# A change to a kernel

A Trainium2 kernel in raw Bass. Each change is traced through the code before it is run; then its result is given, and at the end why.

## The inputs

From the reference program:

~~~python
kernel_name = 'mk_cond_seq_d1_seqx_r4_3995c1'
~~~

The reference program's inputs, by name, type and shape:

~~~text
x: float32 [8, 512, 256]
cond_2048: float32 [8, 512]
mask_BxS_ff1: float32 [8, 512]
L0_cond_norm_w: float32 [256]
L0_cond_norm_b: float32 [256]
L0_cond_q_w: float32 [256, 256]
L0_cond_q_b: float32 [256]
L0_cond_k_w: float32 [256, 256]
L0_cond_k_b: float32 [256]
L0_cond_v_w: float32 [256, 256]
L0_cond_v_b: float32 [256]
L0_cond_emb_w: float32 [512, 512]
L0_cond_emb_b: float32 [512]
L0_cond_sb_norm_w: float32 [256]
L0_cond_sb_norm_b: float32 [256]
L0_cond_out_w: float32 [256, 256]
L0_cond_out_b: float32 [256]
~~~

## The kernel

This version passes the check below. Parts that the changes do not touch are left out, as marked.

~~~python
from contextlib import ExitStack
import concourse.bass as bass
from concourse import mybir
F32 = mybir.dt.float32
BF16 = mybir.dt.bfloat16
ALU = mybir.AluOpType
ACT = mybir.ActivationFunctionType
AXIS_X = mybir.AxisListType.X
P = 128
B, T, D = 8, 512, 256
HEADS = 16
HD = D // HEADS
# ... lines 13 to 15 left out
CH = T // P
KD = D // P
KE = TE // P
GH = 4
NG = HEADS // GH
GC = GH * HD
STEPS = NG * CH
UNITS = STEPS * GH
MAX_LEAD = 6
PAIRS = GH // 2
P_SLOTS = 4
ST_BANKS = 2
PARTS = 3
# ... lines 29 to 34 left out
VW = 32
X_DMAS = 2
QK_DMAS = 2 * KD + 2
V_DMAS = 2
EMB_DMAS = 9
# ... lines 40 to 76 stand in the diff
            (4, 0): 3, (4, 1): 3, (5, 0): 3, (6, 0): 3}
WARM_LAST = 18
WARM_TAIL = 5
def work_at(table, b, step):
    if step not in table or not job_exists(table[step][0], b, table[step][2]):
        return None
    kind, i, db = table[step][0:3]
    return (kind, i, b + db) + table[step][3:]
def of_loop(b, first, middle, last):
# ... lines 86 to 91 stand in the diff
    return work_at(of_loop(b, FIRST_JOBS, JOBS, LAST_JOBS), b, step)
# ... lines 93 to 99 stand in the diff
    i = TURNS.get(step)
    if i is None or not exists(b + i // NG):
        return None
    return i % NG, b + i // NG
def exists(batch):
    return not isinstance(batch, int) or 0 <= batch < B
def job_exists(kind, b, db):
    if isinstance(b, int) and b == B and kind in ("hturn", "outp"):
        return False
    return exists(b + db)
def wait(engine, semaphore, count):
    if not isinstance(count, int) or count > 0:
        engine.wait_ge(semaphore, count)
def wait_apart(engine, met, semaphore, count):
    if not isinstance(count, int):
        engine.wait_ge(met, 1)
    wait(engine, semaphore, count)
def attention_layer(nc, x, cond, mask, norm_w, norm_b, q_w, q_b, k_w, k_b, v_w, v_b,
                    emb_w, emb_b, sb_w, sb_b, out_w, out_b, out):
    with ExitStack() as ctx:
# ... lines 120 to 125 left out
        w_qk = sb("w_qk", [P, KD, NG, 2 * GC])
        w_v = sb("w_v", [P, KD, D])
        w_o = sb("w_o", [P, KD, D])
        w_e = sb("w_e", [P, KE, 2 * D])
# ... lines 130 to 135 left out
        vb_row = sb("vb_row", [P, D])
        ob_row = sb("ob_row", [P, D])
# ... lines 138 to 155 left out
        x_in = sb("x_in", [P, CH, D])
# ... lines 157 to 162 left out
        x_norm = sb("x_norm", [P, CH, D])
        x_norm_t = sb("x_norm_t", [P, KD, T])
# ... lines 165 to 171 left out
        v_plain = sb("v_plain", [P, CH, D])
# ... lines 173 to 177 left out
        y = sb("y", [P, CH, D])
# ... lines 179 to 184 left out
        y_norm = sb("y_norm", [P, CH, D])
        h_tanh = sb("h_tanh", [P, KD, T])
        h_lin = sb("h_lin", [P, KD, T])
        h_t = sb("h_t", [P, KD, T])
        x_res = sb("x_res", [P, CH, D])
        out_sb = sb("out_sb", [P, CH, D])
# ... lines 191 to 194 left out
        qk_dram = nc.dram_tensor("qk_dram", (NG, COPIES, HD, 2 * GH, T), BF16, kind="Internal").ap()
        mask_dram = nc.dram_tensor("mask_dram", (B, PARTS, T), BF16, kind="Internal").ap()
# ... lines 197 to 216 left out
        mask_col_ready = sem("mask_col_ready")
# ... lines 218 to 220 left out
        emb_ready = sem("emb_ready")
# ... lines 222 to 235 left out
        turned = {k: sem(f"{k}_done") for k in ("proj", "yturn", "cturn", "xturn", "hturn", "outp", "vproj")}
# ... lines 237 to 244 left out
        xt_ready = sem("xt_ready")
        v_plain_ready = sem("v_plain_ready")
# ... lines 247 to 270 left out
        def emptied(kind, i, batch):
            if kind == "proj":
                return full_ready, NG * batch + i + 1
            if kind == "yturn":
                return y_ready, NG * batch + i + 1
            of = {"xturn": xt_ready, "vproj": v_plain_ready, "hturn": h_lin_ready, "outp": out_ready}[kind]
            return of, 2 * batch + i + 1
        first_ps = {("xturn", 0): job_ps[:, :], ("xturn", 1): mx_ps[0][:, 0, :], ("proj", 0): mx_ps[0][:, 1, :],
                    ("vproj", 0): mx_ps[1][:, 0, :], ("proj", 1): mx_ps[1][:, 1, :], ("vproj", 1): job_ps[:, :],
                    ("proj", 2): st_ps[0][:, :], ("proj", 3): job_ps[:, :]}
        def job_bank(kind, i, b):
# ... lines 282 to 295 stand in the diff
            for b in (-1, 0, 1):
                body(b)
            with engine.Fori(2, stop) as b:
                body(b)
            for b in range(stop, B + 1):
                body(b)
# ... lines 302 to 306 left out
        def in_prologue(batch, i):
            return isinstance(batch, int) and batch == 0 and i < NG - 1
        def last_body(b):
            return isinstance(b, int) and b == B
        def copies(i, side, own, rest):
            heads = slice(side * GH + PAIRS * own, side * GH + PAIRS * (own + 1))
            of = qk_dram[i, rest:rest + PARTS, :, heads, :].rearrange("s l h t -> l s (h t)")
            return of if side == 0 else of[:, ::-1]
# ... lines 315 to 321 left out
        def fill_halves(engine, i, halves, n):
            engine.wait_ge(copies_saved, 16 * PARTS * (n + 1))
            for half in halves:
                fill_rows(engine, i, half, half)
            engine.wait_ge(rest_saved, 16 * (n + 1))
            for half in halves:
# ... lines 328 to 332 left out
        def _(pe):
            def keep_warm(ps, count):
                for _ in range(count):
                    pe.matmul(ps[:, :], warm_in[:, 0:P], warm_in[:, :], start=True, stop=True)
# ... lines 337 to 340 left out
            for c in range(CH):
                mm = pe.transpose(st_ps[0][:, c * B:(c + 1) * B], mask_in[:, c * P:(c + 1) * P], ident[0:B, 0:B])
            mm.then_inc(mask_turned, 1)
            keep_warm(pv_ps, WARM_MASK)
            def turn_cond():
                pe.wait_ge(silu_ready, 1)
                for k in range(KE):
                    mm = pe.transpose(st_ps[1][:, k * B:(k + 1) * B], cond_silu[:, k * P:(k + 1) * P], ident[0:B, 0:B])
                mm.then_inc(cond_turned, 1)
            def embedding(m):
# ... lines 351 to 358 stand in the diff
                                   start=(k == 0), stop=(k == KE - 1))
                mm.then_inc(emb_ready, 1)
            def max_quad(b, t):
                ahead = t + MAX_LEAD
                mb, step = (b, ahead) if ahead < STEPS else (b + 1, ahead - STEPS)
                if not exists(mb):
                    return
                g, c = step // CH, step % CH
                if c == 0:
                    pe.wait_ge(own_filled[g], OWN_DMAS * 16 * (mb + 1))
                first = isinstance(mb, int) and mb == 0
                for j in range(PAIRS):
                    if first and step == 0:
                        if j == 0:
                            pe.wait_ge(xt_ready, KD)
                            pe.wait_ge(cond_ready, 1)
                        else:
                            pe.wait_ge(v_plain_ready, 1)
                        pe.wait_ge(part0_ready, j + 1)
                    wait(pe, max_done, PAIRS * (STEPS * mb + step - 1) + j + 1)
                    if j == 0 and side_at(b, t - 1):
                        wait(pe, *emptied(*side_at(b, t - 1)))
# ... lines 381 to 388 left out
                    if first:
                        keep_warm(pv_ps, WARM_MAX.get((step, j), 0))
# ... lines 391 to 396 left out
            def st_unit(b, t, h):
                if not exists(b):
                    return
                g, c = t // CH, t % CH
                if c == 0 and h == 0:
                    pe.wait_ge(rest_filled[g], REST_DMAS * 16 * (b + 1))
                    pe.wait_ge(max_filled[g], 2 * 16 * (b + 1))
                    if isinstance(b, int) and b == 0 and g == 0:
# ... lines 405 to 407 left out
                if wide(b, t) and t > WIDE_STEP:
                    pe.wait_ge(exp_done, UNITS * b + u - GH + 1)
                elif wide(b, t) and h >= ST_BANKS:
                    pe.wait_ge(max_done, PAIRS * STEPS * B)
                    pe.wait_ge(max_split, NG * B)
                else:
                    wait(pe, exp_done, UNITS * b + u - ST_BANKS + 1)
# ... lines 415 to 421 stand in the diff
                if c == 0:
                    pe.wait_ge(v_ready, NG * b + g + 1)
                    wait(pe, yt_ready, NG * b + g)
                pe.wait_ge(exp_done, UNITS * b + GH * (t + 1))
                for h in range(GH):
                    mm = pe.matmul(pv_ps[VW * h:VW * (h + 1), :], v_rows[:, c, g * GH + h, :], probs[:, t % P_SLOTS, h, :],
                                   start=(c == 0), stop=(c == CH - 1), tile_position=(0, VW * h), skip_group_check=True)
                mm.then_inc(pv_done, 1)
            def last_rows():
                keep_warm(st_ps[0], WARM_LAST)
                for half in range(2):
                    pe.wait_ge(last_norm[half], 2)
                    for k in range(KD):
                        for c in range(2):
                            mm = pe.transpose(last_ps[half][k][:, c * P:(c + 1) * P],
                                              y_norm[:, 2 * half + c, k * P:(k + 1) * P], ident[:, :])
                        mm.then_inc(last_turned, 1)
                keep_warm(st_ps[0], WARM_TAIL)
                for half in range(2):
                    pe.wait_ge(last_h, half + 1)
                    for c in range(2):
                        tok = (2 * half + c) * P
                        for k in range(KD):
                            mm = pe.matmul(last_out[half][:, c * D:(c + 1) * D], h_t[:, k, tok:tok + P], w_o[:, k, :],
                                           start=(k == 0), stop=(k == KD - 1))
                    mm.then_inc(turned["outp"], 1)
            def turn_x(ps, i, d):
                pe.wait_ge(x_norm_ready, CH * (d + 1))
                for c in range(CH):
                    mm = pe.transpose(ps[:, c * P:(c + 1) * P], x_norm[:, c, i * P:(i + 1) * P], ident[:, :])
                return mm
# ... lines 453 to 459 stand in the diff
                if isinstance(b, int) and (b, t - 1) in EMBEDDING:
                    pe.wait_ge(setup_chain, 6 + EMBEDDING[b, t - 1] + 1)
                if kind == "proj":
# ... lines 463 to 490 stand in the diff
                    return
                kind, i, d = side_at(b, t)
                ps = mx_ps[0][:, 0, :]
                if isinstance(b, int):
                    for back in range(t - 1, t - STEPS, -1):
                        if side_at(b, back):
                            wait(pe, *emptied(*side_at(b, back)))
                            break
                ahead = t + MAX_LEAD
                mb, step = (b, ahead) if ahead < STEPS else (b + 1, ahead - STEPS)
                if not exists(mb):
                    mb, step = B - 1, STEPS - 1
                pe.wait_ge(max_done, PAIRS * (STEPS * mb + step) + 1)
                if kind == "yturn":
                    pe.wait_ge(yt_ready, NG * d + i + 1)
                    for c in range(CH):
                        mm = pe.transpose(ps[:, c * P:(c + 1) * P], y_t[:, c * P:(c + 1) * P], ident[:, :])
                elif kind == "xturn":
                    mm = turn_x(ps, i, d)
                else:
                    pe.wait_ge(y_norm_ready, CH * (d + 1))
                    for c in range(CH):
                        mm = pe.transpose(ps[:, c * P:(c + 1) * P], y_norm[:, c, i * P:(i + 1) * P], ident[:, :])
                mm.then_inc(turned[kind], 1)
            def body(b):
                for t in range(STEPS):
                    st_unit(b, t, 0)
                    st_unit(b, t, 1)
                    max_turn(b, t)
# ... lines 520 to 526 stand in the diff
                        st_unit(b, t, 3)
                    job(t, b)
                    side(t, b)
                    if isinstance(b, int) and b == -1 and t == TURN_STEP:
                        turn_cond()
                    if isinstance(b, int) and (b, t) in EMBEDDING:
                        embedding(EMBEDDING[b, t])
                    if isinstance(b, int) and b == -1 and t in WARM_FIRST:
# ... lines 535 to 541 stand in the diff
            act.activation(cond_tanh[:, :], cond_in[:, :], ACT.Tanh, scale=0.5).then_inc(tanh_ready, 1)
            act.wait_ge(norm_loaded, 2 * 16)
            def exp_unit(b, t, h):
                if not exists(b):
                    return
                u = GH * t + h
                if h == 0:
                    wait(act, pv_done, STEPS * b + t - P_SLOTS + 1)
# ... lines 550 to 556 stand in the diff
                if kind == "proj" and half == 1:
                    if not in_prologue(d, i):
                        return
                    if 0 < i:
                        fill_half(i - 1)
                    wait(act, copies_saved, 16 * PARTS * (NG * d + i))
                    act.activation(qk_parts[:, 0, :], ps, ACT.Identity,
                                   bias=qkb_col[:, i:i + 1]).then_inc(part0_ready, 1)
                elif half == 1:
                    return
                elif kind == "proj":
                    act.wait_ge(turned["proj"], NG * d + i + 1)
                    wait(act, rest_ready, NG * d + i)
                    act.activation(qk_full[:, :], ps, ACT.Identity, bias=qkb_col[:, i:i + 1]).then_inc(full_ready, 1)
                elif kind == "xturn":
                    read_xturn(ps, i, d)
                elif kind == "vproj":
                    act.wait_ge(turned["vproj"], 2 * d + i + 1)
                    wait(act, v_biased_ready, NG * d)
                    act.copy(v_plain[:, 2 * i:2 * i + 2, :], ps.rearrange("p (c f) -> p c f", f=D)
                             ).then_inc(v_plain_ready, 1)
            def read_xturn(ps, i, d):
                act.wait_ge(turned["xturn"], KD * d + i + 1)
                wait(act, turned["proj"], NG * d)
                act.activation(x_norm_t[:, i, :], ps, ACT.Identity, bias=nb_col[:, i:i + 1],
                               scale=nw_col[:, i:i + 1]).then_inc(xt_ready, 1)
            def read_side(b, t):
                if not side_at(b, t):
                    return
                kind, i, d = side_at(b, t)
                if kind == "xturn":
                    read_xturn(mx_ps[0][:, 0, :], i, d)
                elif kind == "hturn":
                    act.wait_ge(turned["hturn"], KD * d + i + 1)
# ... lines 591 to 594 left out
            def tanh_of_h(b, t):
                of = of_loop(b, {}, TANH, LAST_TANH)
                if t not in of or not side_at(b, of[t]):
                    return
                _, i, d = side_at(b, of[t])
# ... lines 600 to 609 left out
            def load_embedding(n):
                with nc.allow_non_contiguous_dma(reason="small vectors, once"):
                    loads = [(w_e[:, k, :], emb_w[k * P:(k + 1) * P, :]) for k in range(KE)]
                    loads += [(sbw_col[:, :], sb_w.rearrange("(k p) -> p k", p=P)),
                              (sbb_col[:, :], sb_b.rearrange("(k p) -> p k", p=P)),
                              (eb_col[:, :], emb_b.rearrange("(k p) -> p k", p=P)),
                              (ob_row[:, :], out_b.rearrange("(a n) -> a n", a=1).broadcast_to((P, D))),
                              (w_o[:, :, :], out_w.rearrange("(k p) n -> p k n", p=P))]
                    assert len(loads) == len(EMBEDDING_LOADS) == EMB_DMAS
                    dst, src = loads[n]
                    act.dma_start(dst, src).then_inc(emb_loaded, 16)
            def yt_copy(b, t):
                n = t // CH - 1
                b, g = (b, n) if n >= 0 else (b - 1, NG - 1)
                if not exists(b):
                    return
                act.wait_ge(pv_done, STEPS * b + CH * (g + 1))
                wait(act, turned["yturn"], NG * b + g)
                act.copy(y_t[:, :], pv_ps[:, :]).then_inc(yt_ready, 1)
            def body(b):
                for t in range(STEPS):
                    exp_unit(b, t, 0)
                    exp_unit(b, t, 1)
                    read_job(b, t - 1, 1)
# ... lines 634 to 636 left out
                    if isinstance(b, int) and b == 0 and t in EMBEDDING_LOADS:
                        load_embedding(EMBEDDING_LOADS.index(t))
                    exp_unit(b, t, 2)
                    exp_unit(b, t, 3)
                    read_job(b, t, 0)
                    read_side(b, t)
                if isinstance(b, int) and b == -1:
# ... lines 644 to 646 left out
            def last_rows():
                act.wait_ge(mod_ready, B)
                act.wait_ge(h_ready, KD * (B - 1))
                for half in range(2):
                    at = half * 2 * P
                    for k in range(KD):
                        act.wait_ge(last_turned, KD * half + k + 1)
                        if k == 1:
# ... lines 655 to 661 stand in the diff
            dve.memset(k_rows[0:HALF + P // 4, 0:NG // 2, :, :].bitcast(F32), TWO_ONES).then_inc(k_preset, 1)
            def mask_rows():
                dve.wait_ge(mask_loaded, 16)
                dve.tensor_scalar(mask_bias[:, :], mask_in[:, :], -1.0, MASKED, ALU.add, ALU.mult).then_inc(setup_chain, 1)
                dve.wait_ge(setup_chain, 1)
# ... lines 667 to 676 left out
                dve.tensor_copy(mask_col[:, :, :], st_ps[0][:, 0:CH * B].rearrange("p (c b) -> p c b", b=B)
                                ).then_inc(mask_col_ready, 1)
# ... lines 679 to 683 left out
                dve.tensor_scalar(cond_silu[:, :], cond_tanh[:, :], 0.5, None, ALU.mult).then_inc(silu_ready, 1)
            def first_parts():
                dve.wait_ge(part0_ready, 1)
                dve.tensor_tensor(qk_rest[:, :], qk_full[:, :], qk_parts[:, 0, :], ALU.subtract).then_inc(rest_ready, 1)
                dve.wait_ge(rest_ready, 1)
# ... lines 689 to 697 stand in the diff
                dve.wait_ge(setup_chain, 6 + 2 * KD)
                for k in range(KD):
                    dve.tensor_scalar(mod_full[:, 0, k, :], emb_t[:, k, :], sbw_col[:, k:k + 1], None, ALU.mult)
                    dve.scalar_tensor_tensor(mod_full[:, 1, k, :], emb_t[:, k, :], sbb_col[:, k:k + 1], emb_t[:, KD + k, :],
                                             ALU.mult, ALU.add).then_inc(setup_chain, 1)
                dve.wait_ge(setup_chain, 6 + 3 * KD)
                dve.tensor_scalar(mod_half[:, :, :, :], mod_full[:, :, :, :], 0.5, None, ALU.mult).then_inc(setup_done, 1)
            def max_pair(b, t, j):
                ahead = t + MAX_LEAD
                mb, step = (b, ahead) if ahead < STEPS else (b + 1, ahead - STEPS)
                if not exists(mb):
                    return
                g, c = step // CH, step % CH
                if c == 0 and j == 0:
                    wait(dve, turned["cturn"], NG * mb + g - 1)
                dve.wait_ge(max_ready, 2 * (PAIRS * (STEPS * mb + step) + j + 1))
# ... lines 714 to 730 left out
            def split_max(b, t):
                if not turn_at(b, t):
                    return
                i, d = turn_at(b, t)
                ps, n = mx_ps[1][0:GH * CH, 0, 0:P], NG * d + i
                dve.wait_ge(turned["cturn"], n + 1)
                if not isinstance(d, int) or n >= 2:
                    lap, slot = (d, i - 2) if i >= 2 else (d - 1, i - 2 + NG)
                    dve.wait_ge(max_filled[slot], 2 * 16 * (lap + 1))
                dve.tensor_copy(max_parts[:, i % 2, 0, :], ps).then_inc(split_chain, 1)
# ... lines 741 to 747 stand in the diff
                    dve.wait_ge(turned["yturn"], NG * d + i + 1)
                    wait(dve, y_ready, NG * d + i)
                    dve.reciprocal(y_recip[:, :, :], by_head[:, :, :, HD]).then_inc(recip_ready, 1)
                    dve.wait_ge(recip_ready, NG * d + i + 1)
                    wait(dve, y_norm_ready, CH * d)
                    dve.tensor_tensor(y[:, :, i * GC:(i + 1) * GC].rearrange("p c (h l) -> p c h l", l=HD),
# ... lines 754 to 760 stand in the diff
                    wait(dve, out_saved, 2 * 16 * d)
                    dve.tensor_tensor(out_sb[:, 2 * i:2 * i + 2, :], job_ps[:, :].rearrange("p (c f) -> p c f", f=D),
                                      x_res[:, 2 * i:2 * i + 2, :], ALU.add).then_inc(out_ready, 1)
            def late_job(b, t, place):
                if not late_at(b, t, place):
                    return
                kind, i, d = late_at(b, t, place)
                if kind == "proj":
# ... lines 769 to 772 left out
                elif kind == "hturn":
                    dve.wait_ge(h_tanh_ready, KD * d + i + 1)
                    wait(dve, turned["outp"], 2 * d)
                    dve.scalar_tensor_tensor(h_t[:, i, :], h_tanh[:, i, :], 1.0, h_lin[:, i, :], ALU.add, ALU.mult
# ... lines 777 to 793 left out
            def stats_at(b, t, place):
                first = isinstance(b, int) and b == -1
                if exists(b + 2) and not first:
                    for at in X_STAT.get((t, place), ()):
# ... lines 798 to 801 left out
                if exists(b - 1) and not last_body(b):
                    for at in Y_STAT.get((t, place), ()):
                        y_stat(b - 1, at)
            def last_stats(part):
                dve.wait_ge(y_ready, NG * (B - 1) + NG - 1 + part)
                first, stop = ((0, D - GC), (D - GC, D))[part]
                for c in range(CH):
                    dve.bn_stats(y_last_stats[:, c, part, :], y[:, c, first:stop]).then_inc(y_bn, 1)
            def last_rows():
# ... lines 811 to 819 left out
                dve.wait_ge(turned["hturn"], KD * (B - 1))
# ... lines 821 to 825 left out
                dve.wait_ge(turned["outp"], 2 * (B - 1))
                for half in range(2):
# ... lines 828 to 836 left out
                    dve.scalar_tensor_tensor(h_t[:, :, at:at + 2 * P], h_tanh[:, :, at:at + 2 * P], 1.0,
# ... lines 838 to 840 left out
                for half in range(2):
                    dve.wait_ge(turned["outp"], 2 * (B - 1) + half + 1)
                    dve.tensor_tensor(out_sb[:, 2 * half:2 * half + 2, :], last_out[half][:, :].rearrange("p (c f) -> p c f", f=D),
                                      x_res[:, 2 * half:2 * half + 2, :], ALU.add).then_inc(out_ready, 1)
            def body(b):
                if isinstance(b, int) and b == -1:
                    for at in range(CH + 1):
                        x_stat(0, at)
                    half_norm(x_in, x_norm, x_negmean, x_rstd, x_rstd_ready, x_norm_ready, 0)
                    mask_rows()
                    dve.memset(k_rows[0:HALF + P // 4, NG // 2:NG, :, :].bitcast(F32), TWO_ONES).then_inc(k_preset, 1)
# ... lines 852 to 870 stand in the diff
                        dve.tensor_copy(cond_t[:, :, :], st_ps[1][:, 0:KE * B].rearrange("p (k b) -> p k b", b=B)).then_inc(cond_ready, 1)
                    if last_body(b) and 0 < t < 3:
                        last_stats(t - 1)
                if last_body(b):
                    last_rows()
            run(dve, body, B - 2)
        @block.gpsimd
        def _(pool):
# ... lines 879 to 918 left out
            def take_rest(b, i, db):
                if not exists(b + db):
                    return
                n = NG * (b + db) + i
                if not in_prologue(b + db, i):
                    pool.wait_ge(full_ready, n + 1)
                    wait(pool, copies_saved, 16 * PARTS * n)
                    pool.tensor_tensor(qk_parts[:, 0, :], qk_full[:, :], zero[:, :].broadcast_to((P, T)), ALU.add
                                       ).then_inc(part0_ready, 1)
                pool.wait_ge(part0_ready, n + 1)
                wait(pool, part1_ready, n)
                wait(pool, part2_ready, n)
                pool.tensor_tensor(qk_rest[:, :], qk_full[:, :], qk_parts[:, 0, :], ALU.subtract).then_inc(rest_ready, 1)
            def take_part2(b, i, db):
                if not exists(b + db):
                    return
                n = NG * (b + db) + i
                pool.wait_ge(part1_ready, n + 1)
                wait(pool, rest_saved, 16 * n)
                pool.tensor_tensor(qk_parts[:, 2, :], qk_rest[:, :], qk_parts[:, 1, :], ALU.subtract).then_inc(part2_ready, 1)
            def values(b, g):
                if not exists(b):
                    return
                n = NG * b + g
                pool.wait_ge(v_plain_ready, 2 * (b + 1))
# ... lines 944 to 948 left out
                wait(pool, pv_done, STEPS * (b - 1) + CH * (g + 1))
# ... lines 950 to 953 left out
            def x_norms(d, chunks):
                wait(pool, turned["xturn"], KD * d)
                root(x_vareps, x_rstd, x_stat_ready, x_rstd_ready, d)
                scale(x_in, x_norm, x_negmean, x_rstd, x_rstd_ready, x_norm_ready, d, chunks)
            def body(b):
                if isinstance(b, int) and b == -1:
                    x_norms(0, 1)
                    presets()
                take_rest(b, 3, 0)
                take_part2(b, 3, 0)
                values(b, 3)
                if exists(b + 1):
                    if isinstance(b, int) and b == -1:
                        pool.wait_ge(mask_col_ready, 1)
                    wait_apart(pool, consts_ready, v_ready, NG * (b + 1))
                    pool.tensor_copy(mask_now[:, :], mask_col[:, :, bass.ds(b + 1, 1)].rearrange("p c b -> p (c b)")
                                     ).then_inc(now_ready, 1)
                if exists(b - 1):
                    if not last_body(b):
# ... lines 973 to 987 stand in the diff
                                       ob_row[:, :].unsqueeze(1).broadcast_to((P, CH, D)), ALU.add).then_inc(res_ready, 1)
                if last_body(b):
                    last_norms()
                take_rest(b, 1, 1)
                take_part2(b, 1, 1)
                if isinstance(b, int) and b == -1:
                    preset_v()
                if exists(b + 1):
# ... lines 996 to 1006 stand in the diff
            def load_x(d):
                for c in range(X_DMAS):
                    sp.dma_start(x_in[:, 2 * c:2 * c + 2, :], batch_of(x_dram, d)[:, 2 * c:2 * c + 2, :]).then_inc(x_loaded, 16)
            load_x(0)
            with nc.allow_non_contiguous_dma(reason="small vectors, once"):
# ... lines 1012 to 1015 left out
                loads = [(w_qk[:, k, :, n * GC:(n + 1) * GC], w[k * P:(k + 1) * P, :].rearrange("p (g c) -> p g c", c=GC))
# ... lines 1017 to 1022 left out
                sp.dma_start(w_v[:, :, :], v_w.rearrange("(k p) n -> p k n", p=P)).then_inc(v_loaded, 16)
                sp.dma_start(vb_row[:, :], v_b.rearrange("(a n) -> a n", a=1).broadcast_to((P, D))).then_inc(v_loaded, 16)
# ... lines 1025 to 1027 left out
            sp.dma_start(mask_dram[:, :, :], mask_parts[:, :, :]).then_inc(mask_saved, 16)
            def spread(b, i, db):
                d, n = b + db, NG * (b + db) + i
                def save(copy, part, ready):
                    sp.wait_ge(ready, n + 1)
# ... lines 1033 to 1045 stand in the diff
                        sp.wait_ge(k_preset, 1)
                    if first and i == 2:
                        sp.wait_ge(k_preset, 2)
                        sp.wait_ge(q_preset, 6)
                    for half in range(2):
# ... lines 1051 to 1053 left out
                if exists(d):
                    fill_halves(sp, i, range(1 if first and i < 2 else 2), n)
            def place_max(b, i):
                if not turn_at(b, TURN_OF[i]):
                    return
                g, d = turn_at(b, TURN_OF[i])
                sp.wait_ge(max_split, NG * d + g + 1)
                for part in range(1 if isinstance(d, int) and d == 0 and g == 0 else 2):
                    sp.dma_start(max_row(g, part), max_parts[:, g % 2, part:part + 1, :]).then_inc(max_filled[g], 16)
            def save_out(d, i):
                wait_apart(sp, maskp_ready, out_ready, 2 * d + i + 1)
                sp.dma_start(batch_of(out_dram, d)[:, 2 * i:2 * i + 2, :], out_sb[:, 2 * i:2 * i + 2, :]
                             ).then_inc(out_saved, 16)
# ... lines 1067 to 1072 stand in the diff
                    sp.dma_start(x_res[:, :, :], batch_of(x_dram, b - 1)).then_inc(res_loaded, 16)
                spread(b, 0, 1)
                if exists(b + 2) and not (isinstance(b, int) and b == -1):
                    wait_apart(sp, maskp_ready, x_norm_ready, CH * (b + 2))
# ... lines 1077 to 1086 stand in the diff
        "L0_cond_k_w", "L0_cond_k_b", "L0_cond_v_w", "L0_cond_v_b", "L0_cond_emb_w", "L0_cond_emb_b",
        "L0_cond_sb_norm_w", "L0_cond_sb_norm_b", "L0_cond_out_w", "L0_cond_out_b"]
def kernel(**inputs):
    import numpy as _np
    import concourse.bacc as _bacc
# ... lines 1092 to 1095 left out
    for name in _INS:
        a = _np.ascontiguousarray(inputs[name])
        arrays[f"in_{name}"] = a
        args.append(nc.dram_tensor(f"in_{name}", a.shape, _mybir.dt.from_np(a.dtype), kind="ExternalInput").ap())
    args.append(nc.dram_tensor("out_0", (B, T, D), F32, kind="ExternalOutput").ap())
# ... lines 1101 to 1103 left out
~~~

## The check

Each version is built for the chip and then run in the instruction-level simulator with its race detector on. The run must end, and the outputs must be finite and agree with the reference within bounds. A version can fail by a data race, a semaphore race, a deadlock, NaN or inf, wrong values, a read of memory that it has not written, or a refusal by the build. The simulator fills memory that was never written with NaN and refuses most reads of bytes that still belong to an earlier tile.

## Change 1, to the kernel above

~~~diff
--- before.py
+++ after.py
@@ -40,37 +40,39 @@
 OWN_DMAS = 6
 REST_DMAS = 4
 TWO_ONES = 1.0 + 0x3F80 / 2 ** 23
-A, Z, AZ = (0,), (1,), (0, 1)
+ALL, MOST, END = (0, 1, 2, 3), (0, 1, 2), (3,)
+A, Z = (0, 1), (2, 3)
 JOBS = {
-    0: ("proj", 3, 0, Z), 1: ("outp", 1, -2, A), 2: ("outp", 1, -2, Z),
-    3: ("proj", 0, 1, A), 4: ("proj", 0, 1, Z), 5: ("vproj", 0, 1, A), 6: ("vproj", 0, 1, Z),
-    7: ("proj", 1, 1, A), 8: ("proj", 1, 1, Z), 9: ("vproj", 1, 1, A), 10: ("vproj", 1, 1, Z),
-    11: ("proj", 2, 1, A), 12: ("proj", 2, 1, Z), 13: ("outp", 0, -1, A), 14: ("outp", 0, -1, Z),
-    15: ("proj", 3, 1, A),
+    0: ("outp", 0, -2, MOST), 1: ("outp", 0, -2, END), 2: ("outp", 1, -2, MOST), 3: ("outp", 1, -2, END),
+    4: ("proj", 0, 1, MOST), 5: ("proj", 0, 1, END), 6: ("vproj", 0, 1, MOST), 7: ("vproj", 0, 1, END),
+    8: ("proj", 1, 1, MOST), 9: ("proj", 1, 1, END), 10: ("vproj", 1, 1, MOST), 11: ("vproj", 1, 1, END),
+    12: ("proj", 2, 1, MOST), 13: ("proj", 2, 1, END), 14: ("proj", 3, 1, MOST), 15: ("proj", 3, 1, END),
 }
-FIRST_JOBS = {1: ("xturn", 0, 1, AZ), 2: ("xturn", 1, 1, AZ), 3: ("proj", 0, 1, AZ), 5: ("vproj", 0, 1, AZ),
-              6: ("proj", 1, 1, AZ), 7: ("vproj", 1, 1, AZ), 8: ("proj", 2, 1, AZ), 15: ("proj", 3, 1, A)}
-SIDE = {0: ("xturn", 0, 1), 1: ("yturn", 3, -1), 2: ("xturn", 1, 1), 5: ("yturn", 0, 0), 7: ("hturn", 0, -1),
-        9: ("yturn", 1, 0), 10: ("hturn", 1, -1), 13: ("yturn", 2, 0)}
-LAST_JOBS = {0: ("proj", 3, 0, Z), 1: ("outp", 1, -2, A), 2: ("outp", 1, -2, Z), 9: ("outp", 0, -1, A),
-             10: ("outp", 0, -1, Z), 11: ("outp", 1, -1, A), 12: ("outp", 1, -1, Z)}
-LAST_SIDE = {1: ("yturn", 3, -1), 5: ("yturn", 0, 0), 6: ("hturn", 0, -1), 7: ("hturn", 1, -1),
+FIRST_JOBS = {1: ("xturn", 0, 1, ALL), 2: ("xturn", 1, 1, ALL), 3: ("proj", 0, 1, ALL), 5: ("vproj", 0, 1, ALL),
+              6: ("proj", 1, 1, ALL), 7: ("vproj", 1, 1, ALL), 8: ("proj", 2, 1, ALL), 11: ("proj", 3, 1, ALL)}
+SIDE = {1: ("yturn", 3, -1), 3: ("xturn", 1, 1), 5: ("yturn", 0, 0), 7: ("hturn", 0, -1),
+        9: ("yturn", 1, 0), 11: ("hturn", 1, -1), 13: ("yturn", 2, 0), 15: ("xturn", 0, 2)}
+SIDE_OF_0 = {1: ("xturn", 0, 1), 3: ("xturn", 1, 1), 5: ("yturn", 0, 0), 9: ("yturn", 1, 0), 13: ("yturn", 2, 0),
+             15: ("xturn", 0, 2)}
+LAST_JOBS = {0: ("outp", 0, -2, MOST), 1: ("outp", 0, -2, END), 2: ("outp", 1, -2, MOST), 3: ("outp", 1, -2, END),
+             10: ("outp", 0, -1, A), 11: ("outp", 0, -1, Z), 12: ("outp", 1, -1, A), 13: ("outp", 1, -1, Z)}
+LAST_SIDE = {1: ("yturn", 3, -1), 5: ("yturn", 0, 0), 7: ("hturn", 0, -1), 8: ("hturn", 1, -1),
              9: ("yturn", 1, 0), 13: ("yturn", 2, 0)}
-LAST_LATE = {(1, 2): ("proj", 3, 0), (7, 2): ("hturn", 0, -1), (8, 2): ("hturn", 1, -1)}
-TANH = {9: 7, 11: 10}
-LAST_TANH = {7: 6, 8: 7}
+LAST_LATE = {(0, 2): ("proj", 3, 0), (9, 0): ("hturn", 0, -1), (9, 2): ("hturn", 1, -1)}
+TANH = {8: 7, 12: 11}
+LAST_TANH = {8: 7, 9: 8}
 WIDE_STEP = 11
 TURNS = {2: 1, 6: 2, 10: 3, 14: 4}
 TURN_OF = {3: 2, 0: 6, 1: 10, 2: 14}
-LATE = {(1, 2): ("proj", 3, 0), (6, 1): ("proj", 0, 1), (11, 1): ("hturn", 0, -1), (10, 1): ("proj", 1, 1),
-        (12, 2): ("hturn", 1, -1), (14, 1): ("proj", 2, 1)}
+LATE = {(0, 2): ("proj", 3, 0), (6, 2): ("proj", 0, 1), (9, 2): ("hturn", 0, -1), (10, 2): ("proj", 1, 1),
+        (13, 2): ("hturn", 1, -1), (14, 2): ("proj", 2, 1)}
 LATE_FIRST = {(11, 0): ("proj", 1, 1), (14, 1): ("proj", 2, 1)}
-X_STAT = {(10, 2): (0,), (11, 0): (1,), (11, 2): (2,), (12, 0): (3,), (13, 0): (4,)}
-Y_STAT = {(2, 2): (0,), (3, 0): (1,), (3, 2): (2,), (4, 0): (3, 4)}
+X_STAT = {(11, 2): (0, 1, 2), (12, 0): (3, 4)}
+Y_STAT = {(2, 2): (0,), (3, 2): (1, 2, 3), (4, 0): (4,)}
 X_STAT_FIRST = 5
 TURN_STEP = 8
-EMBEDDING = {(0, 13): 0, (0, 14): 1, (1, 1): 2, (1, 2): 3}
-EMBEDDING_LOADS = (0, 1, 2, 3, 5, 6, 7, 9, 10)
+EMBEDDING = {(1, 0): 0, (1, 1): 1, (1, 2): 2, (1, 3): 3}
+EMBEDDING_LOADS = (0, 2, 3, 4, 6, 8, 10, 12, 14)
 WARM_FIRST = {2: 5, 8: 4}
 WARM_MASK = 12
 WARM_MAX = {(0, 0): 3, (0, 1): 3, (1, 0): 3, (1, 1): 3, (2, 0): 3, (2, 1): 3, (3, 0): 3, (3, 1): 6,
@@ -86,6 +88,13 @@
     return first if isinstance(b, int) and b == -1 else last if isinstance(b, int) and b == B - 1 else middle
 def wide(b, t):
     return isinstance(b, int) and b == B - 1 and t >= WIDE_STEP
+def pv_steps(b, t):
+    last = isinstance(b, int) and (b == B - 1 and t >= WIDE_STEP or b == B)
+    if last:
+        of = (t - 1,)
+    else:
+        of = (t - 2, t - 1) if t % 2 == 0 else ()
+    return [(b, k) if k >= 0 else (b - 1, k + STEPS) for k in of]
 def job_at(b, step):
     if step < 0:
         b, step = b - 1, step + STEPS
@@ -93,7 +102,7 @@
 def side_at(b, step):
     if step < 0:
         b, step = b - 1, step + STEPS
-    return work_at(of_loop(b, {}, SIDE, LAST_SIDE), b, step)
+    return work_at(of_loop(b, {}, SIDE_OF_0 if isinstance(b, int) and b == 0 else SIDE, LAST_SIDE), b, step)
 def late_at(b, step, place):
     return work_at(of_loop(b, LATE_FIRST, LATE, LAST_LATE), b, (step, place))
 def turn_at(b, step):
@@ -282,14 +291,12 @@
             return first_ps[kind, i] if isinstance(b, int) and b == -1 else job_ps[:, :]
         def bank_freed(t, b):
             if isinstance(b, int) and b == -1:
-                return {7: (xt_ready, 1), 8: (mask_col_ready, 1), 15: (v_plain_ready, 2)}.get(t)
+                return {7: (xt_ready, 1), 8: (mask_col_ready, 1), 11: (v_plain_ready, 2)}.get(t)
             if 0 not in job_at(b, t)[3]:
                 return None
             for back in range(t - 1, t - STEPS, -1):
-                if isinstance(b, int) and b == 0 and back < 0:
-                    return None
                 job = job_at(b, back)
-                if job and 1 in job[3]:
+                if job and 3 in job[3]:
                     return emptied(*job[0:3])
             return None
         def run(engine, body, stop=B - 1):
@@ -351,8 +358,6 @@
                 if m == 0:
                     pe.wait_ge(cond_ready, 1)
                     pe.wait_ge(emb_loaded, EMB_DMAS * 16)
-                    pe.wait_ge(*emptied("proj", 2, 1))
-                if m == KD:
                     pe.wait_ge(*emptied("proj", 3, 1))
                 for k in range(KE):
                     mm = pe.matmul(job_ps[:, m * B:(m + 1) * B], w_e[:, k, m * P:(m + 1) * P], cond_t[:, k, :],
@@ -415,7 +420,6 @@
                 pe.matmul(st_bank(b, t, h), k_rows[0:ROWS_ALL, g, h, c * P:(c + 1) * P],
                           q_rows[0:ROWS_ALL, g, h, :], start=True, stop=True).then_inc(st_ready, 1)
             def pv_step(b, t):
-                b, t = (b, t - 1) if t else (b - 1, STEPS - 1)
                 if not exists(b):
                     return
                 g, c = t // CH, t % CH
@@ -453,7 +457,7 @@
             def job(t, b):
                 if not job_at(b, t):
                     return
-                kind, i, d, halves = job_at(b, t)
+                kind, i, d, quarters = job_at(b, t)
                 ps, freed = job_bank(kind, i, b), bank_freed(t, b)
                 if freed:
                     wait(pe, *freed)
@@ -463,28 +467,30 @@
                     if isinstance(d, int) and d == 0 and i == 0:
                         pe.wait_ge(qk_loaded, QK_DMAS * 16)
                     pe.wait_ge(xt_ready, KD * (d + 1))
-                    for k in halves:
-                        mm = pe.matmul(ps, w_qk[:, k, i, :], x_norm_t[:, k, :], start=(k == 0), stop=(k == KD - 1))
+                    for q in quarters:
+                        h, k = q // KD, q % KD
+                        mm = pe.matmul(ps[:, h * D:(h + 1) * D], w_qk[:, k, i, :], x_norm_t[:, k, h * D:(h + 1) * D],
+                                       start=(k == 0), stop=(k == KD - 1))
                 elif kind == "vproj":
                     if isinstance(d, int) and d == 0:
                         pe.wait_ge(v_loaded, V_DMAS * 16)
                     pe.wait_ge(xt_ready, KD * (d + 1))
-                    for c in halves:
+                    for q in quarters:
+                        c, k = q // KD, q % KD
                         tok = (2 * i + c) * P
-                        for k in range(KD):
-                            mm = pe.matmul(ps[:, c * D:(c + 1) * D], x_norm_t[:, k, tok:tok + P], w_v[:, k, :],
-                                           start=(k == 0), stop=(k == KD - 1))
+                        mm = pe.matmul(ps[:, c * D:(c + 1) * D], x_norm_t[:, k, tok:tok + P], w_v[:, k, :],
+                                       start=(k == 0), stop=(k == KD - 1))
                 elif kind == "xturn":
                     turn_x(ps, i, d).then_inc(turned["xturn"], 1)
                     return
                 else:
                     pe.wait_ge(h_ready, KD * (d + 1))
-                    for c in halves:
+                    for q in quarters:
+                        c, k = q // KD, q % KD
                         tok = (2 * i + c) * P
-                        for k in range(KD):
-                            mm = pe.matmul(ps[:, c * D:(c + 1) * D], h_t[:, k, tok:tok + P], w_o[:, k, :],
-                                           start=(k == 0), stop=(k == KD - 1))
-                if 1 in halves:
+                        mm = pe.matmul(ps[:, c * D:(c + 1) * D], h_t[:, k, tok:tok + P], w_o[:, k, :],
+                                       start=(k == 0), stop=(k == KD - 1))
+                if 3 in quarters:
                     mm.then_inc(turned[kind], 1)
             def side(t, b):
                 if not side_at(b, t):
@@ -520,7 +526,8 @@
                     if wide(b, t):
                         st_unit(b, t, 2)
                         st_unit(b, t, 3)
-                    pv_step(b, t)
+                    for of in pv_steps(b, t):
+                        pv_step(*of)
                     max_quad(b, t)
                     if not wide(b, t):
                         st_unit(b, t, 2)
@@ -535,7 +542,7 @@
                         keep_warm(pv_ps, WARM_FIRST[t])
                 if last_body(b):
                     last_rows()
-            run(pe, body)
+            run(pe, body, B - 2)
         @block.scalar
         def _(act):
             act.wait_ge(cond_loaded, 16)
@@ -550,7 +557,7 @@
                 act.wait_ge(st_ready, UNITS * b + u + 1)
                 act.activation(probs[:, t % P_SLOTS, h, :], st_bank(b, t, h), ACT.Exp).then_inc(exp_done, 1)
             def read_job(b, t, half):
-                if not job_at(b, t) or 1 not in job_at(b, t)[3]:
+                if not job_at(b, t) or 3 not in job_at(b, t)[3]:
                     return
                 kind, i, d, _ = job_at(b, t)
                 ps = job_bank(kind, i, b if t >= 0 else b - 1)
@@ -655,7 +662,7 @@
                             act.wait_ge(last_lin, KD * half + 1)
                         act.activation(h_tanh[:, k, at:at + 2 * P], last_ps[half][k][:, 0:2 * P], ACT.Tanh,
                                        bias=mod_now[:, 1, k:k + 1], scale=mod_now[:, 0, k:k + 1]).then_inc(last_tanh, 1)
-            run(act, body)
+            run(act, body, B - 2)
         @block.vector
         def _(dve):
             dve.memset(warm_in[:, :].bitcast(F32), 0.0).then_inc(warm_ready, 1)
@@ -689,9 +696,9 @@
                 dve.tensor_copy(qk_parts[:, 1, :], qk_rest[:, :]).then_inc(part1_ready, 1)
                 dve.wait_ge(part1_ready, 1)
                 dve.tensor_tensor(qk_parts[:, 2, :], qk_rest[:, :], qk_parts[:, 1, :], ALU.subtract).then_inc(part2_ready, 1)
-            def read_embedding(half):
-                dve.wait_ge(emb_ready, KD * (half + 1))
-                for m in range(KD * half, KD * (half + 1)):
+            def read_embedding():
+                dve.wait_ge(emb_ready, 2 * KD)
+                for m in range(2 * KD):
                     dve.tensor_scalar(emb_t[:, m, :], job_ps[:, m * B:(m + 1) * B], eb_col[:, m:m + 1],
                                       1.0 if m < KD else 0.0, ALU.add, ALU.add).then_inc(setup_chain, 1)
             def mix_embedding():
@@ -741,7 +748,7 @@
                 dve.wait_ge(split_chain, n + 1)
                 dve.tensor_tensor(max_parts[:, i % 2, 1, :], ps, max_parts[:, i % 2, 0, :],
                                   ALU.subtract).then_inc(max_split, 1)
-            def read_job(b, t):
+            def read_y(b, t):
                 if side_at(b, t) and side_at(b, t)[0] == "yturn":
                     _, i, d = side_at(b, t)
                     by_head = mx_ps[0][:, 0, :].rearrange("p (c h w) -> p c h w", h=GH, w=VW)
@@ -754,7 +761,8 @@
                                       by_head[:, :, :, 0:HD],
                                       y_recip[:, :, :].unsqueeze(3).broadcast_to((P, CH, GH, HD)),
                                       ALU.mult).then_inc(y_ready, 1)
-                if job_at(b, t) and job_at(b, t)[0] == "outp" and 1 in job_at(b, t)[3]:
+            def read_out(b, t):
+                if job_at(b, t) and job_at(b, t)[0] == "outp" and 3 in job_at(b, t)[3]:
                     _, i, d, _ = job_at(b, t)
                     dve.wait_ge(turned["outp"], 2 * d + i + 1)
                     dve.wait_ge(res_ready, d + 1)
@@ -852,19 +860,20 @@
                     first_parts()
                     silu_of_cond()
                 for t in range(STEPS):
-                    if isinstance(b, int) and EMBEDDING.get((b, t - 1)) in (1, 3):
-                        read_embedding(b)
-                    read_job(b, t - 1)
+                    if isinstance(b, int) and EMBEDDING.get((b, t - 1)) == 2 * KD - 1:
+                        read_embedding()
+                    read_y(b, t - 1)
+                    split_max(b, t)
+                    read_out(b, t - 1)
                     late_job(b, t, 0)
                     stats_at(b, t, 0)
-                    split_max(b, t)
                     max_pair(b, t, 0)
                     late_job(b, t, 1)
                     stats_at(b, t, 1)
                     max_pair(b, t, 1)
                     late_job(b, t, 2)
                     stats_at(b, t, 2)
-                    if t == 3 and isinstance(b, int) and b == 1:
+                    if t == 4 and isinstance(b, int) and b == 1:
                         mix_embedding()
                     if t == TURN_STEP - 1 and isinstance(b, int) and b == -1:
                         dve.wait_ge(cond_turned, 1)
@@ -973,15 +982,15 @@
                         wait(pool, turned["hturn"], KD * (b - 1))
                         root(y_vareps, y_rstd, y_stat_ready, y_rstd_ready, b - 1)
                         scale(y, y_norm, y_negmean, y_rstd, y_rstd_ready, y_norm_ready, b - 1, CH)
-                if not (isinstance(b, int) and b == -1):
-                    take_rest(b, 0, 1)
-                    take_part2(b, 0, 1)
                 if exists(b - 1):
                     wait(pool, h_lin_ready, KD * (b - 1))
                     if isinstance(b, int) and b == 1:
                         pool.wait_ge(setup_done, 1)
                     pool.tensor_copy(mod_now[:, :, :], mod_half[:, :, :, bass.ds(b - 1, 1)].rearrange("p a k b -> p a (k b)")
                                      ).then_inc(mod_ready, 1)
+                if not (isinstance(b, int) and b == -1):
+                    take_rest(b, 0, 1)
+                    take_part2(b, 0, 1)
                 if exists(b - 1):
                     pool.wait_ge(res_loaded, 16 * b)
                     pool.tensor_tensor(x_res[:, :, :], x_res[:, :, :],
@@ -996,11 +1005,13 @@
                     pool.wait_ge(now_ready, b + 2)
                 values(b + 1, 0)
                 values(b + 1, 1)
+                if exists(b + 2) and not (isinstance(b, int) and b == -1):
+                    x_norms(b + 2, CH)
                 take_rest(b, 2, 1)
                 take_part2(b, 2, 1)
                 values(b + 1, 2)
-                if exists(b + 2):
-                    x_norms(b + 2, CH)
+                if isinstance(b, int) and b == -1:
+                    x_norms(1, CH)
             run(pool, body, B - 2)
         @block.sync
         def _(sp):
@@ -1033,13 +1044,16 @@
                     sp.dma_start(qk_dram[i, copy].rearrange("l h t -> h l t"), qk_parts[:, part, :]
                                  ).then_inc(rest_saved if copy == PARTS else copies_saved, 16)
                 first = isinstance(d, int) and d == 0
+                if i != NG - 1:
+                    place_max(b, i)
                 if exists(d):
                     save(0, 0, part0_ready)
                     save(1, 0, part0_ready)
-                place_max(b, i)
-                if exists(d):
                     save(2, 1, part1_ready)
                     save(3, 2, part2_ready)
+                if i == NG - 1:
+                    place_max(b, i)
+                if exists(d):
                     if first and i == 0:
                         sp.wait_ge(mask_saved, 16)
                         sp.wait_ge(q_preset, 3)
@@ -1067,6 +1081,7 @@
             def body(b):
                 spread(b, 3, 0)
                 if exists(b - 2) and not last_body(b):
+                    save_out(b - 2, 0)
                     save_out(b - 2, 1)
                 if exists(b - 1):
                     wait_apart(sp, maskp_ready, out_ready, 2 * (b - 1))
@@ -1077,10 +1092,9 @@
                     load_x(b + 2)
                 spread(b, 1, 1)
                 spread(b, 2, 1)
-                if exists(b - 1):
+                if isinstance(b, int) and b >= B - 1:
                     save_out(b - 1, 0)
-                    if isinstance(b, int) and b >= B - 1:
-                        save_out(b - 1, 1)
+                    save_out(b - 1, 1)
             run(sp, body, B - 2)
             sp.wait_ge(out_saved, 2 * 16 * B)
 _INS = ["x", "cond_2048", "mask_BxS_ff1", "L0_cond_norm_w", "L0_cond_norm_b", "L0_cond_q_w", "L0_cond_q_b",
~~~

### Trace

1. Hunks in order.
- Tables: jobs split into quarters; `SIDE` shifts xturn 0 to step 15 with db 2; new `SIDE_OF_0`; late, tanh, stat and embedding steps move.
- `pv_steps`: two pv steps at even t, one in the wide tail. `side_at` uses `SIDE_OF_0` for b = 0.
- `bank_freed`: key 15 becomes 11, "last half" becomes quarter 3, the b = 0 early return goes.
- `embedding`: one wait on proj 3 of batch 1 (job_ps).
- `job`: quarters; proj becomes two 256-column groups in job_ps.
- PE and ACT `run` stop at B-2. ACT `read_job` tests 3.
- DVE: `read_embedding` single; `read_job` splits into `read_y`/`read_out`; `split_max` moves between them; `mix_embedding` at t = 4.
- Pool: mod_now copy before `take_rest(b, 0, 1)`; x_norms before `take_rest(b, 2, 1)`.
- SP: `place_max` first except i = 3; both `save_out(b-2, ·)` at the body's start.

2. Do the quarters accumulate rightly? proj q = 0, 1 are h = 0, k = 0, 1; q = 2, 3 are h = 1. MOST ends with h = 1, k = 0 (`start`), END adds k = 1. The Trainium skill's PSUM page says a `first_mm` clears the whole bank's bits but not its data. At q = 2 the h = 0 group is already complete, so nothing is lost. Between MOST and END, PE runs st and max in other banks. A and Z in LAST_JOBS split after a complete group.

3. Who frees job_ps? Job 4 in body 0 scans back through 3..-11 and finds (-1, 11), proj 3: `full_ready` >= 4. In a middle body job 0 finds (b-1, 15), job 2 finds outp 0, job 4 finds outp 1. END jobs lack quarter 0 and need no wait. Body -1 job 11 waits `v_plain_ready` 2, the reader of vproj 1 in the same bank. All reuses have their reader named.

4. Embedding in job_ps at (1, 0)..(1, 3): jobs 0..3 of body 1 are outp of batch -1, so absent. m = 0 waits `full_ready` 8, raised by ACT at (0, 15). Nine loads issue at body 0 steps 0..14, and `emb_loaded` 144 covers them. DVE reads at t = 4 after `emb_ready` 4. Job (1, 4) waits setup_chain 6 + 3 + 1 = 10, and four reads raise 6 to 10. `mix_embedding` at t = 4 waits the same 10.

5. pv coverage: t = 2 gives 0, 1; t = 0 gives 14, 15 of b-1. Body 7: t = 10 gives 8, 9; t = 11 gives 10; t = 12 gives 11; (8, 0) gives (7, 15). No step is missed or doubled. Can exp starve for probs slots? exp of t waits step t-4; for t = 5 that is step 1, issued at PE t = 2. pv at t waits exp of t-1, whose four st units were issued before. Group 0 ends at t = 4, yturn 0 is at t = 5, and step 4's pv at t = 6 waits `yt_ready`.

6. xturn 0 of batch b+2 at (b, 15). `turn_x` waits x_norm_ready 4(b+3). Pool's x_norms(b+2) waits `turned["xturn"]` 2(b+2), met at side 3, then statistics from DVE (11, 2) and (12, 0). Ahead of it pool needs only `values(b+1, 1)`: pv_done 16b + 8, met at PE t = 8, and vproj 1 at step 11. x_norm_t[:, 0, :] still serves proj 3 of b+1 in jobs 14, 15: `wait(act, turned["proj"], NG * d)` with d = b+2 requires that job, issued before the side on PE. The skill states MATMULs complete in program order, so the vproj reads are covered too.

7. The mx_ps bank after side 15: `max_quad(b+1, 0)` evaluates `side_at(b+1, -1)`, which gives (b, 15), and waits xt_ready. In body 1 that looks up SIDE_OF_0. Symbolic bodies are 2..5, so the batch reaches at most 7; body 6 is an int and `job_exists` removes batch 8. This is why PE and ACT stop at B-2.

8. proj 3 at jobs 14, 15: are the g = 3 rows of batch b still being read? Those st units run at t = 12..15, and units 2, 3 of step 15 precede `job(15)` on PE. The refill follows part0_ready, full_ready and `turned["proj"]`, so it comes after those reads. proj 2 ends at 13, after g = 2's st at 8..11; proj 1 at 9, after 4..7.

9. Prologue stall: ACT at (-1, 11) now waits rest_ready 3. Pool's `take_rest(-1, 2, 1)` needs part0_ready 3 (ACT t = 9), part1_ready 2 (DVE (11, 0)) and its own part2. ACT's t = 9 wait on copies_saved 96 needs that same DVE (11, 0), which needs PE's step-10 max work. PE's step 10 needs own_filled[0], filled earlier. v_plain_ready 2 came at ACT t = 7. There is no cycle, and x_norms(1) stays last in that body.

10. SP order: spread(b, 0, 1) now waits the t = 6 split before saving. That split needs max_filled[0], placed in spread(b-1, 2, 1). The t = 10 split needs slot 1 from spread(b, 3, 0), whose saves need DVE (0, 2). The t = 14 split needs slot 2 from spread(b, 0, 1). Each is earlier in SP's program. own_filled[0] for PE t = 10 needs DVE (6, 2), after the split at 6.

11. Pool's earlier mod_now copy at b = 1 waits setup_done from DVE t = 4, and the delayed take_rest(1, 0, 1) is first needed by DVE at (6, 2). Does the overwrite meet an unfinished read? `h_lin_ready` 2(b-1) covers the h_lin reads; the tanh body is left out. In middle bodies `take_rest(b, 3, 0)` also waits full_ready from ACT (b-1, 15), later than the tanh at 12. In body 8 no `take_rest` ran before the copy in either version.

12. Outputs: outp of b-2 is read by DVE at t = 2 and 4; SP saves both, then loads x_res after out_ready 2(b-1). Body 7 saves batches 5 and 6, body 8 saves 7: each once, total 16 DMAs, matching `2 * 16 * B`. DVE's split at t = 2 before `read_out` needs cturn, which PE issues before job 2's wait.

13. Last batch: hturn sides 7, 8; tanh 8, 9; h_t at (9, 0), (9, 2); outp at 10. PE's `max_quad(7, 9)` waits only h_lin from ACT step 8, so DVE's late work at 9 does not close a loop.

14. No printed line shows a fault. The riskiest new access is the x_norm_t rewrite at step 15, closed by `wait(act, turned["proj"], NG * d)`. Residual doubt lies in the left-out waits of the tanh, y_stat and last_rows parts. The forecast is a pass.

Verdict before the run: it passes the check (chance of passing: 84 in 100).

### Result

The version passed the check. It also gave the right result on a Trainium2 chip.

## Why change 1 passed

A near version deadlocked:

~~~text
DeadlockException: Deadlock detected!
simulate(): machine quiescent with 15 timeline(s) still parked — deadlock:
  The program has branches, so an instruction said to be still to come may never run.
  Core 0: PE is stuck at I-1894 (Matmult, kernel.py:455): x_norm_ready (Sem175) is 32 and must be >= 36. Everything found on this core that adds to it has run; DVE I-3362 (TensorScalarPtr, kernel.py:736) is the last in program order.
  Core 0: DVE is stuck at I-4338 (TensorReduce, kernel.py:722): max_ready (Sem146) is 472 and must be >= 474. PE I-1150 (Matmult, kernel.py:391) adds 1 on each pass of its loop, and PE is stuck in that loop at I-1894; 103 more instructions would add to it.
[cut]
~~~

From that version to this one:

~~~diff
--- before.py
+++ after.py
@@ -543,5 +543,5 @@
                 if last_body(b):
                     last_rows()
-            run(pe, body)
+            run(pe, body, B - 2)
         @block.scalar
         def _(act):
@@ -663,5 +663,5 @@
                         act.activation(h_tanh[:, k, at:at + 2 * P], last_ps[half][k][:, 0:2 * P], ACT.Tanh,
                                        bias=mod_now[:, 1, k:k + 1], scale=mod_now[:, 0, k:k + 1]).then_inc(last_tanh, 1)
-            run(act, body)
+            run(act, body, B - 2)
         @block.vector
         def _(dve):
~~~

The easiest place to break is the new side entry `15: ("xturn", 0, 2)`, which works two batches ahead. `exists` answers True for any loop variable that is not an int, so a symbolic body never drops a batch that is out of range.

With the default `stop=B - 1`, the `Fori(2, stop)` covers bodies 2 to 6. At body 6 the entry names batch 8, and `pe.wait_ge(x_norm_ready, CH * (d + 1))` asks for 4 * 9 = 36. Eight batches give 4 * 8 = 32. That is the message's PE wait exactly. DVE's 474 is the first max of body 7 (batch 7, step 6: 64 * 7 + 4 * 6 + 2). PE never reaches the matmuls for it, because it is parked in its loop.

`run(pe, body, B - 2)` ends the loop at body 5, whose entry names batch 7. Body 6 is then an int and `job_exists` removes batch 8. `run(act, body, B - 2)` matches it on the reader's side; otherwise ACT would wait for `turned["xturn"]` 17 (likely, not run alone). The kernel before change 1 reached only one batch ahead in `SIDE`, so stop `B - 1` was safe there. The rule comes from the code; the message confirms it.

The trace in hindsight. The forecast was right. Step 7 decided it: it gives the symbolic range 2..5, the top batch 7 and the reason for the new stop, although step 14 then named the x_norm_t rewrite as riskiest. Steps 13 and 6 say "only" too soon. Step 13 says `max_quad(7, 9)` "waits only h_lin"; it also waits max_done, 2 * (112 + 14) + 1 = 253 for the first pair, which DVE raises at step 8, so the conclusion stands. Step 6 says that ahead of `x_norms` Pool "needs only `values(b+1, 1)`"; `take_rest(b, 1, 1)` and `take_part2(b, 1, 1)` also stand ahead of it, and the second waits part1_ready of proj 1, which `LATE` places at DVE (10, 2), before the statistics, so that conclusion stands too. Steps 11 and 14 leave tanh, y_stat and last_rows waits open as left out; the pass settles those doubts for the simulator's run, and the chip gave the right result.

To carry over. When a software-pipelined table entry reaches further ahead, add its largest batch offset to the last symbolic loop value on every engine that uses the entry, because a guard that tests only ints cannot drop the out-of-range batch.
